# A change to a kernel

A Trainium2 kernel in raw Bass. Each change is traced through the code before it is run; then its result is given, and at the end why.

## The inputs

From the reference program:

~~~python
kernel_name = 'mk_decoder_postln_d1_seqx_r8_75a005'
~~~

The reference program's inputs, by name, type and shape:

~~~text
x: float32 [32, 64, 256]
ctx_2048: float32 [32, 64, 256]
L0_attn_Wq: float32 [256, 2048]
L0_attn_bq: float32 [2048]
L0_attn_Wc: float32 [256, 1]
L0_attn_bc: float32 [1]
L0_attn_Wk: float32 [256, 128]
L0_attn_bk: float32 [128]
L0_attn_Wv: float32 [256, 128]
L0_attn_bv: float32 [128]
L0_attn_Wlk: float32 [256, 2048]
L0_attn_blk: float32 [2048]
L0_attn_Wlv: float32 [256, 2048]
L0_attn_blv: float32 [2048]
L0_attn_qn_w: float32 [128]
L0_attn_kn_w: float32 [128]
L0_attn_sink_k: float32 [16, 128]
L0_attn_sink_v: float32 [16, 128]
L0_attn_Wo: float32 [2048, 256]
L0_attn_bo: float32 [256]
L0_xattn_Wh: float32 [2, 128, 128]
L0_xattn_wg_w: float32 [256, 256]
L0_xattn_wo_w: float32 [256, 256]
L0_xattn_gn_gamma: float32 [256]
L0_xattn_gn_beta: float32 [256]
L0_ffn_Wr: float32 [8, 256]
L0_ffn_Wg: float32 [8, 176, 256]
L0_ffn_Wu: float32 [8, 176, 256]
L0_ffn_Wd: float32 [8, 256, 176]
L0_ffn_Wsg: float32 [352, 256]
L0_ffn_Wsu: float32 [352, 256]
L0_ffn_Wsd: float32 [256, 352]
~~~

## The kernel

This version passes the check below. Parts that the changes do not touch are left out, as marked.

~~~python
from contextlib import ExitStack
import numpy as np
import concourse.bass as bass
from concourse import mybir
F32 = mybir.dt.float32
F32R = mybir.dt.float32r
BF16 = mybir.dt.bfloat16
U32 = mybir.dt.uint32
I32 = mybir.dt.int32
ALU = mybir.AluOpType
ACT = mybir.ActivationFunctionType
AX_X = mybir.AxisListType.X
P = 128
B, S, D = 32, 64, 256
TOK = B * S
TILES = TOK // P
KD = D // P
NH, HD = 16, 128
G = 4
ST = NH // G
STEPS = TILES * ST
GW = G * HD
BLK = 16
NC = S // BLK
NE_ = B * NC
# ... lines 26 to 31 left out
RH = D // HD
NE, EF, SF = 8, 176, 352
# ... lines 34 to 36 left out
CH = 4
CHUNKS = TILES // CH
CT = CH * P
PARTS = 3
# ... lines 41 to 47 stand in the diff
CW_BANKS = (4, 5, 6, 7, 0, 2, 1, 4)
EH = EF // 2
# ... lines 50 to 55 left out
XD = D + 2
# ... lines 57 to 64 left out
def wait(eng, sem, value):
    if not (isinstance(value, int) and value <= 0):
        eng.wait_ge(sem, value)
def carry(nc, stats):
    nc.vector.tensor_copy(stats[:, 101:102], stats[:, 0:1])
def program(nc, a, out, scratch):
    with ExitStack() as ctx:
        def sb(name, shape, dt=F32):
# ... lines 73 to 85 stand in the diff
            "rot_c": sb("rot_c", [P, 2, HD]),
            "rot_s": sb("rot_s", [P, 2, ROT]),
            "ckT": sb("ckT", [P, NE_]),
            "sink_rows": sb("sink_rows", [P, D]),
            "stats": sb("stats", [P, 128]),
            "w_parts": sb("w_parts", [P, CT], BF16),
            "wds_raw": sb("wds_raw", [P, 2, D]),
# ... lines 93 to 100 stand in the diff
        mem["routed_rows"] = routed_rows
        mem["cleared"] = ctx.enter_context(nc.semaphore("cleared"))
        mem["bo_loaded"] = ctx.enter_context(nc.semaphore("bo_loaded"))
        mem["sinks_placed"] = ctx.enter_context(nc.semaphore("sinks_placed"))
        mem["scattered"] = [ctx.enter_context(nc.semaphore(f"scattered{f}")) for f in range(CHUNKS)]
        mem["first_sent"] = [[ctx.enter_context(nc.semaphore(f"first_sent{i}{t}")) for t in range(CH)] for i in range(2)]
# ... lines 107 to 120 stand in the diff
def prologue(nc, a, scratch, mem, banks):
    w_split, wo, ident = mem["w_split"], mem["wo"], mem["ident"]
    arena = mem["arena"]
    prod = mem["qk_bias"][:, :, :].rearrange("p i n -> p (i n)")
    raw = [arena[:, 0:4096], arena[:, 4096:8192], arena[:, 0:4096]]
# ... lines 126 to 128 left out
    late = arena[:, KEPT0:ARENA]
# ... lines 130 to 146 left out
    bv_c = late[:, 2528:2529]
    bc_b = late[:, 2529:2530]
    logit = late[:, 2530:2546]
    weight = late[:, 2546:2562]
    one = [late[:, 2562 + i:2563 + i] for i in range(6)]
    mask = late[:, 2568:2568 + G * NK]
# ... lines 153 to 159 stand in the diff
            mem["used"].append(handle.num)
            return handle
# ... lines 162 to 181 left out
        def _(sp):
            sp.dma_start(x_blk, a["x"].rearrange("(e r) d -> e r d", r=BLK)).then_inc(loaded_blk, 16)
            sp.dma_start(x_t, a["xT"].rearrange("(k p) n -> p k n", p=P)[:, :, 0:P]).then_inc(x_loaded, 16)
            sp.dma_start(wo[:, :, :], a["Wo"].rearrange("(h p) n -> p h n", p=P)).then_inc(loaded_wo, 16)
# ... lines 186 to 193 left out
            for g in range(ST):
                for i, name in enumerate(("bq", "blk")):
                    sp.dma_start(mem["qk_bias"][:, i, g * GW:(g + 1) * GW],
                                 a[name][:, g * GW:(g + 1) * GW].partition_broadcast(P)).then_inc(mem["bias_loaded"][min(g, 1)], 16)
        @block.scalar
        def _(act):
            act.dma_start(wc_b, a["Wc"].partition_broadcast(P)).then_inc(loaded_blk, 16)
            act.dma_start(bc_b, a["bc"].partition_broadcast(P)).then_inc(loaded_blk, 16)
            for dst, src in ((sink_vT, a["sink_vT"]), (blvT, a["blvT"])):
                act.dma_start(dst, src).then_inc(loaded_sink, 16)
            act.dma_start(ident[:, :], a["ident"]).then_inc(ident_loaded, 16)
            act.dma_start(whT, a["WhT"].rearrange("h e d -> e h d")).then_inc(whT_loaded, 16)
            def high(i, k):
                src, hi, _ = halves_of(i, k)
                nc.scalar.activation(hi, src, ACT.Copy).then_inc(split_hi, 1)
# ... lines 209 to 216 stand in the diff
                             (wv6, a["Wv"].rearrange("(k p) n -> p k n", p=P)),
                             (bk_b, a["bk"].partition_broadcast(P)), (bv_c, a["bvT"])):
                act.dma_start(dst, src).then_inc(loaded_entry_w, 16)
            for dst, src in ((cos_e, a["cos_entry"]), (sin_e, a["sin_entry"]),
                             (cos_t, a["cos_token"]), (sin_t, a["sin_token"]),
                             (norm_w[:, 0, :], a["qn_w"].partition_broadcast(P)),
                             (norm_w[:, 1, :], a["kn_w"].partition_broadcast(P)), (mask, a["mask"])):
                act.dma_start(dst, src).then_inc(loaded_const, 16)
# ... lines 225 to 231 left out
            nc.scalar.activation(entryT, banks[0][:, 0:KD * P].rearrange("p (k e) -> p k e", k=KD),
                                 ACT.Copy).then_inc(entryT_copied, 1)
            act.wait_ge(cv_raw, 1)
            nc.scalar.activation(cvT, banks[2][:, 0:P], ACT.Identity, bias=bv_c).then_inc(cvT_done, 1)
            for i in (0, 2):
                act.wait_ge(cw_ready, i + 1)
                nc.scalar.activation(cw[:, 2 * i * D:2 * (i + 1) * D], banks[CW_BANKS[i]][:, :], ACT.Copy,
                                     scale=0.5).then_inc(cw_by_act, 1)
            act.wait_ge(loaded_raw[2], 16)
            high(2, 0)
            for i in (4, 6):
                act.wait_ge(cw_ready, i + 1)
                nc.scalar.activation(cw[:, 2 * i * D:2 * (i + 1) * D], banks[CW_BANKS[i]][:, :], ACT.Copy,
                                     scale=0.5).then_inc(cw_by_act, 1)
        @block.gpsimd
        def _(pool):
# ... lines 248 to 254 left out
            pool.dma_start(mem["sink_rows"][SINK0 + NH:SINK0 + SINKS, :], a["bo"]).then_inc(bo_loaded, 16)
# ... lines 256 to 258 left out
            nc.gpsimd.tensor_scalar(sink_l[:, SINK0:SINK0 + (lw + 1) * (NH - 1) + 1:lw + 1], sink_vT, 0.5, None,
                                    ALU.mult).then_inc(pool_own, 1)
            pool.wait_ge(pool_own, 5)
            nc.gpsimd.tensor_scalar(sink_l[:, lw - 1::lw], blvT, 0.5, None, ALU.mult).then_inc(sink_l_ready, 1)
            pool.wait_ge(x_loaded, 16)
            nc.gpsimd.tensor_copy(mem["x_parts"][:, 0], x_t).then_inc(pool_own, 1)
# ... lines 265 to 267 left out
            nc.gpsimd.tensor_scalar(one[1], one[0], 1.0 / HD, RMS_EPS, ALU.mult, ALU.add).then_inc(pool_own, 1)
# ... lines 269 to 271 left out
        def _(dve):
# ... lines 273 to 291 left out
            def low(i, k):
                src, hi, lo = halves_of(i, k)
# ... lines 294 to 301 left out
                nc.vector.scalar_tensor_tensor(out=mem["rot_c"][:, i, :], in0=cos_t, scalar=float(HD) ** 0.5,
                                               in1=norm_w[:, i, :], op0=ALU.mult, op1=ALU.mult)
# ... lines 304 to 338 left out
            nc.vector.tensor_tensor(rows, banks[3][SINK0:SINK0 + SINKS, 0:D], rows, ALU.add).then_inc(sink_rows_done, 1)
# ... lines 340 to 345 left out
        def _(pe):
# ... lines 347 to 373 left out
            for i in range(NH // 2):
# ... lines 375 to 378 left out
                nc.tensor.matmul(banks[CW_BANKS[i]][:, :], cvT, wo[:, 2 * i:2 * i + 2, :], start=True, stop=True).then_inc(cw_ready, 1)
            pe.wait_ge(sink_rows_done, 1)
            pe.wait_ge(ck_ready, 1)
            nc.tensor.transpose(banks[3][:, D:D + P], ck_rot, ident[:, :]).then_inc(ck_turned, 1)
# ... lines 383 to 390 left out
def store_cw(eng, scratch, mem, half):
# ... lines 392 to 394 left out
    for c in range(NC):
        eng.dma_start(to[c, :, cols, :], cw[c::NC, cols, :]).then_inc(mem["cw_stored"], 16)
def attention(nc, a, scratch, mem, banks):
    cursor = [0]
    def carve(n):
        cursor[0] += n
        return mem["arena"][:, cursor[0] - n:cursor[0]]
    wv_raw = mem["arena"][:, 0:KD * NH * HD].rearrange("p (k n) -> p k n", k=KD)
    v_sb = [carve(GW) for _ in range(ST)]
# ... lines 404 to 414 stand in the diff
    rot_part = carve(2 * G * ROT)
# ... lines 416 to 428 stand in the diff
    ss, inv = stats[:, 8:16], stats[:, 16:24]
    mx, sums, rsums = stats[:, 24:32], stats[:, 32:40], stats[:, 40:48]
# ... lines 431 to 433 left out
    bank_q, bank_k, bank_v, bank_t0, bank_t1, bank_s, bank_p, bank_o = banks
    with ExitStack() as ctx:
        def sem(name):
            handle = ctx.enter_context(nc.semaphore(name))
            mem["used"].append(handle.num)
            return handle
        q_proj, k_proj, v_proj = sem("q_proj"), sem("k_proj"), sem("v_proj")
        q_biased, k_biased, v_copied = sem("q_biased"), sem("k_biased"), sem("v_copied")
        summed_sq, ms_ready, inv_ready = sem("summed_sq"), sem("ms_ready"), sem("inv_ready")
        cos_part, sin_part, rotated, normed = sem("cos_part"), sem("sin_part"), sem("rotated"), sem("normed")
        q_turned, k_turned, qT_copied, kT_copied = sem("q_turned"), sem("k_turned"), sem("qT_copied"), sem("kT_copied")
        ck_placed, scored, maxed, s_shifted = sem("ck_placed"), sem("scored"), sem("maxed"), sem("s_shifted")
        exped, e_summed, e_recip, probs = sem("exped"), sem("e_summed"), sem("e_recip"), sem("probs")
        p_turned, pT_copied, ctx_ready, ctx_copied = sem("p_turned"), sem("pT_copied"), sem("ctx_ready"), sem("ctx_copied")
        x_loaded, res_loaded, cw_loaded = sem("x_loaded"), sem("res_loaded"), sem("cw_loaded")
        x_high, x_split = sem("x_high"), sem("x_split")
        pc_turned, pcT_copied, o_ready = sem("pc_turned"), sem("pcT_copied"), sem("o_ready")
# ... lines 451 to 456 stand in the diff
        def has(s0, g, lag):
            return not isinstance(s0, int) or 0 <= s0 + g - lag < STEPS
        def tiles(eng, tile):
            tile(0, 0)
            tile(1, ST)
            with eng.Fori(2, TILES) as t:
# ... lines 463 to 465 left out
        def _(sp):
# ... lines 467 to 469 left out
            def at(view, t):
                return view[t] if isinstance(t, int) else view[bass.ds(t, 1)][0]
            def tokens(t):
                wait(sp, x_split, t - 1)
                sp.dma_start(x_t, at(xT, t)).then_inc(x_loaded, 16)
            def rest(t):
                wait(sp, h_summed, t)
# ... lines 477 to 505 stand in the diff
                wait(pe, free, s)
                n = 0
                for k in range(KD):
                    for xs, part in ((x_hi, 0), (x_lo, 0), (x_hi, 1)):
                        last = nc.tensor.matmul(bank[:, :], xs[:, k, :], w_split[:, i, part, k, g * GW:(g + 1) * GW],
# ... lines 511 to 513 left out
            def tile(t, s0):
                for g in range(ST):
                    s = s0 + g
                    if isinstance(t, int) and t == 0 and g == 2:
# ... lines 518 to 540 stand in the diff
                            nc.tensor.matmul(bank_o[:, 0:D], pcT, cw_t, start=False, stop=False)
                            nc.tensor.matmul(bank_o[:, 0:D], sinkT[SINK0:SINK0 + SINKS, :],
                                             mem["sink_rows"][SINK0:SINK0 + SINKS, :], start=False,
                                             stop=True).then_inc(o_ready, 1)
                    if has(s0, g, 3):
# ... lines 546 to 552 left out
                        if g == 2:
                            nc.tensor.transpose(bank_p[0:PC + NH, 256:256 + P], p_comp, ident[:, :]).then_inc(pc_turned, 1)
                    if has(s0, g, 2):
                        wait(pe, s_shifted, s - 2)
                        wait(pe, kT_copied, s - 1)
                        wait(pe, qT_copied, s - 1)
# ... lines 559 to 570 left out
                    if has(s0, g, 3):
                        wait(pe, pT_copied, s - 2)
                        wait(pe, v_copied, s - 2)
                        wait(pe, qT_copied, min(s - 1, STEPS) if isinstance(s, int) else s - 1)
# ... lines 575 to 584 left out
            pe.wait_ge(kT_copied, STEPS)
            keep_running(nc, mem, bank_t1, 55)
        @block.scalar
        def _(act):
            def tile(t, s0):
# ... lines 590 to 602 stand in the diff
                            wait(act, pc_turned, t)
                        wait(act, ctx_ready, s - 3)
                        if isinstance(t, int) and t == 0 and g == 3:
                            act.wait_ge(zeroed, 5)
                        src = bank_p[:, 0:256].rearrange("p (a q) -> p a q", a=2)
# ... lines 608 to 612 left out
                        if g == 2:
                            wait(act, o_ready, t - 1)
                            for b in range(2):
                                nc.scalar.activation(pcT[b * PC:(b + 1) * PC, b * S:(b + 1) * S],
                                                     bank_p[0:PC, 256 + b * S:256 + (b + 1) * S], ACT.Copy)
                            nc.scalar.activation(sinkT[SINK0:SINK0 + NH, :], bank_p[PC:PC + NH, 256:256 + P],
                                                 ACT.Copy).then_inc(pcT_copied, 1)
                    if has(s0, g, 2):
                        wait(act, s_shifted, s - 1)
# ... lines 622 to 628 stand in the diff
                        for h in range(2 * G):
                            if h == G:
                                wait(act, k_biased, s + 1)
                            last = nc.scalar.activation(squares[:, h * HD:(h + 1) * HD], qk_b[:, h * HD:(h + 1) * HD], ACT.Square,
                                                        accum_out=ss[:, h:h + 1])
# ... lines 634 to 639 stand in the diff
        def _(dve):
            nc.vector.memset(pT, 0.0).then_inc(zeroed, 1)
            nc.vector.memset(pcT, 0.0).then_inc(zeroed, 1)
            nc.vector.memset(sinkT[SINK0:P, :], 1.0).then_inc(zeroed, 1)
            def wv_down(k, c0, c1):
                return nc.vector.tensor_tensor(w_split[:, 2, 1, k, c0:c1], wv_raw[:, k, c0:c1],
                                               w_split[:, 2, 0, k, c0:c1].bitcast(F32), ALU.subtract).then_inc(wv_split, 1)
            wv_down(0, 0, NH * HD)
            def split(t):
                wait(dve, x_loaded, t * 16)
                wait(dve, v_proj, t * ST)
                nc.vector.tensor_copy(x_hi, x_t).then_inc(x_high, 1)
                wait(dve, x_high, t)
                nc.vector.tensor_tensor(x_lo, x_t, x_hi.bitcast(F32), ALU.subtract).then_inc(x_split, 1)
            def tile(t, s0):
                for g in range(ST):
# ... lines 656 to 658 left out
                    if has(s0, g, 1):
                        r = rot[(g + 1) % 2]
                        wait(dve, cos_part, s)
                        wait(dve, sin_part, s)
                        rr = heads(r, 2 * G)[:, :, 0:ROT]
                        nc.vector.tensor_tensor(rr, rr, heads(rot_part, 2 * G), ALU.add).then_inc(rotated, 1)
# ... lines 665 to 670 stand in the diff
                        wait(dve, h_stats, t)
                        carry(nc, stats)
                        nc.vector.bn_aggr(mv, bn).then_inc(h_mv, 1)
                    if has(s0, g, 2):
# ... lines 675 to 681 left out
                        nc.vector.tensor_tensor(shifted[:, :, S:NK], sc[:, :, S:NK], over(mx[:, G:2 * G], NC + 1),
                                                ALU.subtract).then_inc(s_shifted, 1)
                    if has(s0, g, 0):
                        if isinstance(t, int) and t == 0 and g < 2:
                            dve.wait_ge(bias_loaded[g], 32 if g == 0 else 32 * (ST - 1))
                        wait(dve, summed_sq, s)
                        wait(dve, sin_part, s)
# ... lines 689 to 694 left out
                    if has(s0, g, 2):
# ... lines 696 to 703 left out
                        nc.vector.tensor_tensor(heads(p_loc, G), e_sb[:, :, 0:S], over(rsums[:, 0:G], S), ALU.mult)
                        if gg == 0:
                            wait(dve, pc_turned, t)
                        nc.vector.tensor_tensor(p_comp[:, gg * G * NC:(gg + 1) * G * NC].rearrange("p (h c) -> p h c", h=G),
# ... lines 708 to 713 stand in the diff
                                                ALU.add).then_inc(k_biased, 1)
                        wait(dve, k_turned, s - 1)
                        wait(dve, q_biased, s + 1)
                        wait(dve, k_biased, s + 1)
                        nc.vector.tensor_tensor(
                            rot[g % 2].rearrange("p (i h d) -> p i h d", i=2, h=G),
                            qk_b.rearrange("p (i h d) -> p i h d", i=2, h=G),
                            mem["rot_c"][:, :, :].unsqueeze(2).to_broadcast([P, 2, G, HD]), ALU.mult).then_inc(cos_part, 1)
# ... lines 722 to 730 stand in the diff
        @block.gpsimd
        def _(pool):
            pool.dma_start(ctx_sink := p_comp[:, 0:NH], a["sink_kT"]).then_inc(sinks_placed, 16)
            pool.wait_ge(sinks_placed, 16)
            for k in range(ST):
                for b in range(2):
                    nc.gpsimd.tensor_copy(kT[k][:, :, b, NK - 1:NK], ctx_sink[:, k * G:(k + 1) * G].unsqueeze(2)).then_inc(zeroed, 1)
            def tile(t, s0):
                for g in range(ST):
                    s = s0 + g
                    if has(s0, g, 1):
                        wait(pool, scored, s - ST)
# ... lines 743 to 745 left out
                        src = qk_b.rearrange("p (i h d) -> p i h d", i=2, h=G)
# ... lines 747 to 752 left out
                        last.then_inc(sin_part, 1)
                        wait(pool, inv_ready, s - 1)
                        wait(pool, summed_sq, s)
# ... lines 756 to 762 left out
                        nc.gpsimd.tensor_tensor(r, r, over(inv, HD), ALU.mult).then_inc(normed, 1)
                    if g == ST - 1 and has(s0, 0, ST):
                        rsqrt_var(t - 1)
                    if has(s0, g, 1):
                        gg = (g + ST - 1) % ST
                        tt = t if g else t - 1
                        src = (ckT_at(tt)).rearrange("p (b c) -> p b c", b=2)
# ... lines 770 to 772 left out
            def ckT_at(t):
                return mem["ckT"][:, t * 2 * NC:(t + 1) * 2 * NC] if isinstance(t, int) else mem["ckT"][:, bass.ds(t * (2 * NC), 2 * NC)]
            def rsqrt_var(t):
                wait(pool, h_mv, t + 1)
                nc.gpsimd.tensor_tensor(var_eps, mv[:, 1:2], ln_eps, ALU.add).then_inc(var_ready, 1)
                wait(pool, var_ready, t + 1)
# ... lines 779 to 785 stand in the diff
    mixT = low[:, 0:RH * P].rearrange("p (h q) -> p h q", h=RH)
    cursor = [RH * P]
    def carve(n):
        cursor[0] += n
        assert cursor[0] <= ARENA - 2 * TILES * D
# ... lines 791 to 797 stand in the diff
    assert cursor[0] <= FFN_KEPT0
    raw = raw_weights(mem)
    wd_raw = mem["wo"][0:EH, :, :]
    wds_raw = [mem["wds_raw"][:, 0, :], mem["wds_raw"][:, 1, :], mem["sink_rows"][:, :]]
    gu, wd, wds, _ = ffn_weights(mem)
    wo_w, gamma, beta, wr, before = ffn_small(mem)
# ... lines 804 to 806 left out
    with ExitStack() as ctx:
        def sem(name):
            return ctx.enter_context(nc.semaphore(name))
        cT_loaded = [sem(f"cT_loaded{i}") for i in range(2)]
        xg_ready, v_ready, xg_copied, v_stored = sem("xg_ready"), sem("v_ready"), sem("xg_copied"), sem("v_stored")
# ... lines 812 to 815 left out
        wd_hi_ready, wds_high, small_loaded = sem("wd_hi_ready"), sem("wds_high"), sem("small_loaded")
# ... lines 817 to 827 left out
        def _(sp):
            cTv = a["ctxT"].rearrange("(h p) n -> p h n", p=P)
            def load(t0, n):
                sp.dma_start(cT[t0 // RING % 2][:, :, t0 % RING * P:(t0 % RING + n) * P],
                             cTv[:, :, t0 * P:(t0 + n) * P]).then_inc(cT_loaded[t0 // RING % 2], 16)
# ... lines 833 to 841 left out
            sp.wait_ge(v_ready, RING)
            load(2 * RING, RING)
            for k in range(KD):
                sp.wait_ge(ffn_lo, 2 * (k + 1))
                load_raw(sp, a, mem, "upT", k)
            sp.wait_ge(v_ready, 2 * RING)
# ... lines 848 to 866 stand in the diff
                        pe.wait_ge(mem["ctx_loaded"], 16)
                    else:
                        pe.wait_ge(cT_loaded[t // RING % 2], 16 * (t // (2 * RING) + 1))
                    for h in range(RH):
                        last = nc.tensor.matmul(b_xg[i][:, D + h * P:D + (h + 1) * P], gram[:, h, :], buffer(t)[:, h, :],
# ... lines 872 to 877 stand in the diff
                    last.then_inc(v_ready, 1)
                if t > 0:
                    wait(pe, xg_copied, t)
                    for b in range(2):
                        for h in range(RH):
# ... lines 883 to 886 left out
            nc.tensor.matmul(b_s[0:S, 0:RH * S], zero[:, 0:S], zero[:, 0:RH * S], start=False, stop=True).then_inc(s_closed, 1)
            keep_running(nc, mem, psum[:, 4 * 512:5 * 512], 60)
        @block.scalar
        def _(act):
            for t in range(TILES):
                kind, q = quarter.get(t, (None, 0))
                if kind in ("gate", "up"):
# ... lines 894 to 899 stand in the diff
            act.wait_ge(mix_ready, 1)
            for h in range(RH):
                for b in range(2):
                    nc.scalar.activation(mixT[b * S:(b + 1) * S, h, b * S:(b + 1) * S], mix[0:S, h * S:(h + 1) * S], ACT.Copy)
        @block.vector
        def _(dve):
            nc.vector.memset(mixT, 0.0).then_inc(zeroed, 1)
            nc.vector.memset(zero, 0.0).then_inc(zeroed, 1)
            for t in range(TILES):
                wait(dve, v_ready, t + 1)
                nc.vector.tensor_copy(v_all[:, t, :], b_v[t % 2]).then_inc(v_stored, 1)
                kind, q = quarter.get(t, (None, 0))
                if kind == "down":
                    dve.wait_ge(wd_loaded, 32)
                    nc.vector.tensor_copy(quarter_of(kind, 0, q), quarter_of(kind, None, q)).then_inc(wd_hi_ready, 1)
                elif kind is not None:
                    dve.wait_ge(ffn_hi, q + 1 + 4 * (kind == "up"))
                    nc.vector.tensor_tensor(quarter_of(kind, 1, q), quarter_of(kind, None, q),
                                            quarter_of(kind, 0, q).bitcast(F32), ALU.subtract).then_inc(ffn_lo, 1)
            dve.wait_ge(s_closed, 1)
            dve.wait_ge(decay_loaded, 16)
            nc.vector.tensor_tensor(mix[0:S, :], b_s[0:S, 0:RH * S], decay[0:S, :], ALU.mult).then_inc(decayed, 1)
# ... lines 922 to 926 left out
            dve.wait_ge(v_stored, TILES)
# ... lines 928 to 947 left out
RING = 4
# ... lines 949 to 962 left out
def feed_forward(nc, a, mem, psum, out, routed_rows, y_rows, f32r):
    arena, x1, ident, stats = mem["arena"], mem["x1"], mem["ident"], mem["stats"]
    x1_row = mem["x1_row"]
# ... lines 966 to 970 left out
    cursor = [RH * P]
    def carve(n):
        cursor[0] += n
        assert cursor[0] <= FFN_KEPT0
        return low[:, cursor[0] - n:cursor[0]]
# ... lines 976 to 985 left out
    wo_w, gamma, beta, wr, before = ffn_small(mem)
# ... lines 987 to 999 left out
    wg = mem["wg"]
# ... lines 1001 to 1029 left out
    which, row = arena[:, m0 + 800:m0 + 800 + NBLK], arena[:, m0 + 840:m0 + 840 + NBLK]
# ... lines 1031 to 1052 left out
    with ExitStack() as ctx:
        def sem(name):
            return ctx.enter_context(nc.semaphore(name))
# ... lines 1056 to 1080 left out
        def has(b):
            return 0 <= b < NBLK
# ... lines 1083 to 1112 left out
        def _(pe):
# ... lines 1114 to 1155 left out
            def count(f):
# ... lines 1157 to 1165 left out
                src = seen if f else zero[:, 0:NE]
# ... lines 1167 to 1356 left out
        def _(act):
# ... lines 1358 to 1459 left out
            def h_high(b):
                act.wait_ge(h_turned, b + 1)
                wait(act, y_done, b - 1)
                nc.scalar.activation(hh[b % 2], b_h[b % 2], ACT.Copy).then_inc(hh_ready, 1)
            def keep(b):
                act.wait_ge(y_done, b + 1)
                if b >= YS:
                    act.wait_ge(y_sent[b % YS], 16 * (b // YS))
                nc.scalar.activation(ys[b % YS], b_y[b % 2], ACT.Identity, scale=xs[b % XS][:, D + 1:D + 2]).then_inc(ys_ready, 1)
# ... lines 1469 to 1485 left out
            for q in range(CHUNKS):
                act.wait_ge(t_bias, q + 1)
                norm(lambda t: x1[:, q * CH + t, :], lambda t: x1[:, q * CH + t, :], norm_o if q % 2 else norm_h,
                     CH if q < CHUNKS - 1 else CH // 2).then_inc(t_normed, 1)
        @block.vector
        def _(dve):
# ... lines 1492 to 1500 left out
            def moments(srcs, buffers, stats_sem, mv_sem, neg_sem, n):
# ... lines 1502 to 1511 left out
                nc.vector.tensor_scalar(neg.unsqueeze(2), mv[:, :, 0:1], -1.0, None, ALU.mult).then_inc(neg_sem, 1)
            def moments_o(f):
                dve.wait_ge(o_ready, f + 1)
                wait(dve, o_bias, f)
                o = b_f[f % 2].rearrange("p (h t e) -> p h t e", h=RH, t=CH)
                moments(lambda t: o[:, :, t, :], norm_o, o_stats, o_mv, o_neg, f + 1)
            def gate_n(f):
                dve.wait_ge(n_scaled, f + 1)
                dve.wait_ge(gate_stored, f + 1)
                nc.vector.tensor_tensor(turned[f % 2], turned[f % 2], gateT[:, f * CH * D:(f + 1) * CH * D], ALU.mult).then_inc(wy_ready, 1)
# ... lines 1522 to 1527 stand in the diff
                moments(lambda t: y[f % 2][:, t * D:(t + 1) * D], norm_h, h_stats, h_mv, h_neg, f + 1)
            def top(f):
# ... lines 1530 to 1532 left out
                nc.vector.tensor_tensor(score, lg, over(smax, NE), ALU.subtract).then_inc(less, 1)
# ... lines 1534 to 1809 left out
def constants():
# ... lines 1811 to 1829 left out
    before = (np.arange(NE)[None] < np.arange(NE)[:, None]).astype(np.float32).reshape(1, -1)
# ... lines 1831 to 1833 left out
def kernel(**inputs):
# ... lines 1835 to 1864 left out
    scratch = nc.dram_tensor("cw_scratch", (NE_ * NH, D), F32, kind="Internal").ap()
# ... lines 1866 to 1868 left out
~~~

## The check

Each version is built for the chip and then run in the instruction-level simulator with its race detector on. The run must end, and the outputs must be finite and agree with the reference within bounds. A version can fail by a data race, a semaphore race, a deadlock, NaN or inf, wrong values, a read of memory that it has not written, or a refusal by the build. The simulator fills memory that was never written with NaN and refuses most reads of bytes that still belong to an earlier tile.

## Change 1, to the kernel above

~~~diff
--- before.py
+++ after.py
@@ -41,7 +41,7 @@
 RMS_EPS = 1e-6
 LN_EPS = 1e-5
 GN_EPS = 1e-3
-KEPT0 = 9728
+KEPT0 = 9600
 ARENA = KEPT0 + 2848
 SCALE = float(HD) ** -0.5
 CW_AGAIN = NH // 2 - 1
@@ -73,13 +73,9 @@
             return ctx.enter_context(nc.sbuf_tensor(name, shape, dt))
         mem = {
             "w_split": sb("w_split", [P, 3, 2, KD, NH * HD], F32R),
-            "wo": sb("wo", [P, NH, D]),
-            "x1_row": sb("x1", [P, TILES, XD]),
             "arena": sb("arena", [P, ARENA]),
             "x_parts": sb("x_parts", [P, 2, KD, P], F32R),
             "gram": sb("gram", [P, RH, HD]),
-            "wh": sb("wh", [P, RH, HD]),
-            "wg": sb("wg", [P, KD, D]),
             "ident": sb("ident", [P, P]),
             "identb": sb("identb", [P, P], BF16),
             "maskb": sb("maskb", [P, G * NK], BF16),
@@ -93,8 +89,8 @@
         }
         routed_rows = nc.dram_tensor("routed_rows", (ROWS, XD), F32, kind="Internal").ap()
         y_rows = nc.dram_tensor("y_rows", (2 * TOK + ROWS, D), F32, kind="Internal").ap()
-        mem["x1"] = mem["x1_row"][:, :, 0:D]
-        mem["x1_flat"] = mem["x1_row"][:, :, :].rearrange("p t d -> p (t d)")[:, 0:TILES * D]
+        mem["x1_rows"] = nc.dram_tensor("x1_rows", (TILES, P, D), F32, kind="Internal").ap()
+        mem["x1_slots"] = mem["arena"][:, TILES * D:2 * TILES * D].rearrange("p (t d) -> p t d", t=TILES)
         psum = ctx.enter_context(nc.psum_tensor("psum", [P, 8 * 512], F32))
         banks = [psum[:, i * 512:(i + 1) * 512] for i in range(8)]
         mem["used"] = []
@@ -107,14 +103,27 @@
         mem["y_sent"] = [ctx.enter_context(nc.semaphore(f"y_sent{i}")) for i in range(YS)]
         mem["cw_stored"] = ctx.enter_context(nc.semaphore("cw_stored"))
         mem["wg_loaded"] = ctx.enter_context(nc.semaphore("wg_loaded"))
+        mem["wh_loaded"] = ctx.enter_context(nc.semaphore("wh_loaded"))
+        mem["x1_stored"] = ctx.enter_context(nc.semaphore("x1_stored"))
+        mem["x1_back"] = [ctx.enter_context(nc.semaphore(f"x1_back{q}")) for q in range(CHUNKS)]
+        mem["x1_loaded"] = [ctx.enter_context(nc.semaphore(f"x1_loaded{q}")) for q in range(CHUNKS)]
         mem["wv_loaded"] = ctx.enter_context(nc.semaphore("wv_loaded"))
         mem["ctx_loaded"] = ctx.enter_context(nc.semaphore("ctx_loaded"))
         mem["raw_loaded"] = ctx.enter_context(nc.semaphore("raw_loaded"))
         mem["bias_loaded"] = [ctx.enter_context(nc.semaphore(f"bias_loaded{i}")) for i in range(2)]
         with nc.sbuf_tensor("qk_bias", [P, 2, NH * HD], F32) as qk_bias:
             mem["qk_bias"] = qk_bias
-            prologue(nc, a, scratch, mem, banks)
-            attention(nc, a, scratch, mem, banks)
+            with nc.sbuf_tensor("wo_raw", [P, NH, D], F32, side="right") as wo, \
+                    nc.sbuf_tensor("x_block", [P, TILES * D], F32, side="right") as x_block:
+                mem["wo"], mem["x1_flat"] = wo, x_block[:, :]
+                prologue(nc, a, scratch, mem, banks)
+            with nc.sbuf_tensor("wo_parts", [P, 2, NH, D], F32R, side="right") as wo_parts, \
+                    nc.sbuf_tensor("ctx_parts", [P, 2, GW], F32R, side="right") as ctx_parts:
+                mem["wo_parts"], mem["ctx_parts"] = wo_parts, ctx_parts
+                attention(nc, a, scratch, mem, banks)
+            for name, shape in (("wo", [P, NH, D]), ("x1_row", [P, TILES, XD]), ("wg", [P, KD, D])):
+                mem[name] = ctx.enter_context(nc.sbuf_tensor(name, shape, F32, side="right"))
+            mem["x1"] = mem["x1_row"][:, :, 0:D]
             mixing(nc, a, mem, psum)
         with nc.sbuf_tensor("ffn_parts", [P, 2 * NH * HD], F32R) as ffn_parts:
             feed_forward(nc, a, mem, psum, out, routed_rows, y_rows, ffn_parts)
@@ -153,7 +162,7 @@
     lw = SINK0 + SINKS
     sink_l = spare[:, 0:NH * lw]
     x_t = first_ctx(mem)
-    whT = mem["wg"][:, 0, :].rearrange("p (h d) -> p h d", h=RH)
+    whT = late[:, 0:256].rearrange("p (h d) -> p h d", h=RH)
     with ExitStack() as ctx:
         def sem(name):
             handle = ctx.enter_context(nc.semaphore(name))
@@ -209,8 +218,6 @@
             act.wait_ge(gram_ready, 1)
             nc.scalar.activation(mem["gram"][:, :, :], banks[2][:, 0:RH * HD].rearrange("p (h e) -> p h e", h=RH),
                                  ACT.Copy).then_inc(gram_copied, 1)
-            act.dma_start(mem["wh"][:, :, :], a["Wh"].rearrange("h d e -> d h e")).then_inc(mem["wg_loaded"], 16)
-            act.dma_start(mem["wg"][:, :, :], a["wg_w"].rearrange("(k p) n -> p k n", p=P)).then_inc(mem["wg_loaded"], 16)
             act.wait_ge(w_logits, 1)
             nc.scalar.activation(weight, logit, ACT.Exp).then_inc(w_exp, 1)
             for dst, src in ((wk6, a["Wk"].rearrange("(k p) n -> p k n", p=P)),
@@ -404,11 +411,12 @@
     shifted = heads(carve(G * NK), G)
     e_sb = heads(carve(G * NK), G)
     p_loc = carve(G * S)
-    ctxT = carve(GW)
     cw_t = carve(D)
     x_res = carve(D)
     h_sb = carve(D)
-    assert cursor[0] >= KD * NH * HD
+    x_t = carve(D).rearrange("p (k n) -> p k n", k=KD)
+    assert cursor[0] <= KD * NH * HD
+    cursor[0] = KD * NH * HD
     qk_b = carve(2 * GW)
     squares = carve(2 * GW)
     rot = [carve(2 * GW), carve(2 * GW)]
@@ -416,13 +424,15 @@
     qT = carve(GW)
     p_comp = carve(PC + NH)
     pcT = carve(P)
-    x_t = carve(D).rearrange("p (k n) -> p k n", k=KD)
     assert cursor[0] <= KEPT0
     cursor[0] = KEPT0
     pT = carve(GW).rearrange("p (h q) -> p h q", h=G)
     kT = [carve(G * 2 * NK).rearrange("p (h b k) -> p h b k", h=G, b=2) for _ in range(ST)]
     sinkT = carve(P)
-    w_split, wo, x1, ident = mem["w_split"], mem["wo"], mem["x1"], mem["ident"]
+    w_split, ident = mem["w_split"], mem["ident"]
+    wo, wo_hi, wo_lo = mem["wo"], mem["wo_parts"][:, 0], mem["wo_parts"][:, 1]
+    ctx_hi, ctx_lo = mem["ctx_parts"][:, 0], mem["ctx_parts"][:, 1]
+    slots = mem["x1_slots"]
     x_hi, x_lo = mem["x_parts"][:, 0], mem["x_parts"][:, 1]
     stats = mem["stats"]
     neg_half = stats[:, 0:8]
@@ -451,6 +461,7 @@
         h_summed, h_stats, h_mv, rstd_ready, x1_ready = sem("h_summed"), sem("h_stats"), sem("h_mv"), sem("rstd_ready"), sem("x1_ready")
         var_ready = sem("var_ready")
         zeroed, sinks_placed = sem("zeroed"), mem["sinks_placed"]
+        wo_high, wo_split, ctx_split, x1_stored = sem("wo_high"), sem("wo_split"), sem("ctx_split"), mem["x1_stored"]
         wv_high, wv_split = sem("wv_high"), sem("wv_split")
         bias_loaded = mem["bias_loaded"]
         block = ctx.enter_context(nc.Block())
@@ -477,29 +488,51 @@
                 sp.dma_start(x_res, at(xr, t)).then_inc(res_loaded, 16)
                 wait(sp, o_ready, t)
                 sp.dma_start(cw_t, at(cwr, t)).then_inc(cw_loaded, 16)
+            def keep(t):
+                wait(sp, x1_ready, t)
+                dst = mem["x1_rows"][t - 1] if isinstance(t, int) else mem["x1_rows"][bass.ds(t - 1, 1)][0]
+                src = slots[:, TILES - 1, :] if isinstance(t, int) and t == TILES else h_sb
+                sp.dma_start(dst, src).then_inc(x1_stored, 16)
+            def back(q, n=RING):
+                sp.wait_ge(x1_stored, 16 * (q * RING + n))
+                sp.dma_start(slots[:, q * RING:q * RING + n, :],
+                             mem["x1_rows"][q * RING:q * RING + n].rearrange("t p d -> p t d")).then_inc(mem["x1_back"][q], 16)
             rows_of = mem["routed_rows"].rearrange("(t p r) d -> t p r d", p=P, r=8)
             nothing = mem["wds_raw"][:, :, :].rearrange("p i d -> p (i d)")[:, 0:XD].unsqueeze(1).to_broadcast([P, 8, XD])
             def clear(t):
                 sp.dma_start(at(rows_of, t), nothing).then_inc(mem["cleared"], 16)
-            tokens(1)
             store_cw(sp, scratch, mem, 0)
             store_cw(sp, scratch, mem, 1)
             sp.wait_ge(mem["cw_stored"], 16 * 2 * NC)
             sp.wait_ge(wv_split, 3)
+            tokens(1)
             rest(0)
             clear(0)
             with sp.Fori(1, TILES - 1) as t:
                 tokens(t + 1)
                 rest(t)
+                keep(t)
                 clear(t)
             for t in range(TILES - 1, ROWS // (8 * P)):
                 clear(t)
             rest(TILES - 1)
+            keep(TILES - 1)
             sp.dma_start(first_ctx(mem), a["ctxT"].rearrange("(h p) n -> p h n", p=P)[:, :, 0:P]).then_inc(mem["ctx_loaded"], 16)
             sp.wait_ge(q_biased, STEPS)
             sp.wait_ge(k_biased, STEPS)
             for k in range(KD):
                 load_raw(sp, a, mem, "gateT", k)
+            sp.wait_ge(summed_sq, STEPS)
+            back(1)
+            sp.wait_ge(sin_part, STEPS)
+            sp.wait_ge(cos_part, STEPS)
+            back(0)
+            sp.dma_start(mem["rot_c"][:, :, :], a["Wh"].rearrange("h d e -> d h e")).then_inc(mem["wh_loaded"], 16)
+            sp.wait_ge(k_turned, STEPS - 1)
+            back(2)
+            sp.wait_ge(k_turned, STEPS)
+            back(3, RING - 1)
+            keep(TILES)
         @block.tensor
         def _(pe):
             def project(s, g, i, bank, free, done):
@@ -518,23 +551,26 @@
                         keep_running(nc, mem, bank_o, 45)
                     if has(s0, g, 2):
                         wait(pe, normed, s - 1)
-                        wait(pe, ctx_copied, s - 3)
                         wait(pe, kT_copied, s - 2)
                         src = rot[g % 2]
-                        for j in range(G):
-                            last = nc.tensor.transpose(bank_t0[:, j * P:(j + 1) * P], src[:, j * HD:(j + 1) * HD], ident[:, :])
-                        last.then_inc(q_turned, 1)
                         for j in range(G):
                             last = nc.tensor.transpose(bank_t1[:, j * P:(j + 1) * P],
                                                        src[:, GW + j * HD:GW + (j + 1) * HD], ident[:, :])
                         last.then_inc(k_turned, 1)
+                        wait(pe, ctx_split, s - 3)
+                        for j in range(G):
+                            last = nc.tensor.transpose(bank_t0[:, j * P:(j + 1) * P], src[:, j * HD:(j + 1) * HD], ident[:, :])
+                        last.then_inc(q_turned, 1)
                     if has(s0, g, 4):
-                        wait(pe, ctx_copied, s - 3)
+                        wait(pe, ctx_split, s - 3)
+                        if isinstance(t, int) and t == 1:
+                            pe.wait_ge(wo_split, g + 1)
                         if g == 0:
                             wait(pe, h_summed, t - 1)
                         for j in range(G):
-                            nc.tensor.matmul(bank_o[:, 0:D], ctxT[:, j * P:(j + 1) * P], wo[:, g * G + j, :],
-                                             start=g == 0 and j == 0, stop=False)
+                            for m, (c, w) in enumerate(((ctx_hi, wo_hi), (ctx_hi, wo_lo), (ctx_lo, wo_hi))):
+                                nc.tensor.matmul(bank_o[:, 0:D], c[:, j * P:(j + 1) * P], w[:, g * G + j, :],
+                                                 start=g == 0 and j == 0 and m == 0, stop=False)
                         if g == ST - 1:
                             wait(pe, pcT_copied, t)
                             wait(pe, cw_loaded, t * 16)
@@ -590,13 +626,13 @@
                 for g in range(ST):
                     s = s0 + g
                     if has(s0, g, 2):
-                        wait(act, q_turned, s - 1)
+                        wait(act, k_turned, s - 1)
                         wait(act, scored, s - 2)
-                        nc.scalar.activation(qT, bank_t0[:, :], ACT.Copy).then_inc(qT_copied, 1)
-                        wait(act, k_turned, s - 1)
                         nc.scalar.activation(kT[(g + 2) % ST][:, :, :, 0:S],
                                              bank_t1[:, :].rearrange("p (h b k) -> p h b k", h=G, b=2),
                                              ACT.Copy).then_inc(kT_copied, 1)
+                        wait(act, q_turned, s - 1)
+                        nc.scalar.activation(qT, bank_t0[:, :], ACT.Copy).then_inc(qT_copied, 1)
                     if has(s0, g, 3):
                         wait(act, p_turned, s - 2)
                         if g == 2:
@@ -622,7 +658,7 @@
                         nc.scalar.activation(e_sb, shifted, ACT.Exp, scale=SCALE).then_inc(exped, 1)
                     if has(s0, g, 3):
                         wait(act, ctx_ready, s - 2)
-                        nc.scalar.activation(ctxT, bank_t0[:, :], ACT.Copy, scale=0.5).then_inc(ctx_copied, 1)
+                        nc.scalar.activation(ctx_hi, bank_t0[:, :], ACT.Copy, scale=0.5).then_inc(ctx_copied, 1)
                     if has(s0, g, 0):
                         wait(act, q_biased, s + 1)
                         wait(act, ms_ready, s)
@@ -634,6 +670,10 @@
                         last.then_inc(summed_sq, 1)
                         wait(act, v_proj, s + 1)
                         nc.scalar.activation(v_sb[g], bank_v[:, :], ACT.Copy).then_inc(v_copied, 1)
+                        if isinstance(s, int) and 1 <= s <= ST:
+                            if s == 1:
+                                act.wait_ge(mem["cw_stored"], 16 * 2 * NC)
+                            nc.scalar.activation(wo_hi[:, (s - 1) * G:s * G, :], wo[:, (s - 1) * G:s * G, :], ACT.Copy).then_inc(wo_high, 1)
             nc.scalar.activation(w_split[:, 2, 0, 1, :], wv_raw[:, 1, :], ACT.Copy).then_inc(wv_high, 1)
             tiles(act, tile)
         @block.vector
@@ -665,6 +705,7 @@
                     if g == ST - 1 and has(s0, 0, ST):
                         wait(dve, o_ready, t)
                         wait(dve, res_loaded, t * 16)
+                        wait(dve, x1_stored, (t - 1) * 16)
                         nc.vector.tensor_tensor(h_sb, bank_o[:, 0:D], x_res, ALU.add).then_inc(h_summed, 1)
                         wait(dve, h_summed, t)
                         nc.vector.bn_stats(bn, h_sb).then_inc(h_stats, 1)
@@ -708,6 +749,10 @@
                                                 e_sb[:, :, S:S + NC], over(rsums[:, G:2 * G], NC), ALU.mult)
                         nc.vector.tensor_tensor(p_comp[:, PC + gg * G:PC + (gg + 1) * G].unsqueeze(2), e_sb[:, :, NK - 1:NK],
                                                 rsums[:, G:2 * G].unsqueeze(2), ALU.mult).then_inc(probs, 1)
+                    if has(s0, g, 3):
+                        wait(dve, ctx_copied, s - 2)
+                        nc.vector.scalar_tensor_tensor(out=ctx_lo, in0=bank_t0[:, :], scalar=0.5, in1=ctx_hi.bitcast(F32),
+                                                       op0=ALU.mult, op1=ALU.subtract).then_inc(ctx_split, 1)
                     if has(s0, g, 0):
                         wait(dve, k_proj, s + 1)
                         nc.vector.tensor_tensor(qk_b[:, GW:2 * GW], bank_k[:, :], mem["qk_bias"][:, 1, g * GW:(g + 1) * GW],
@@ -722,9 +767,17 @@
                         if isinstance(t, int) and t == 0 and g == 0:
                             wv_down(1, GW, NH * HD)
                             dve.wait_ge(wv_split, 3)
+                        if isinstance(s, int) and ST - 1 <= s < 2 * ST - 1:
+                            i = s - ST + 1
+                            dve.wait_ge(wo_high, i + 1)
+                            nc.vector.tensor_tensor(wo_lo[:, i * G:(i + 1) * G, :], wo[:, i * G:(i + 1) * G, :],
+                                                    wo_hi[:, i * G:(i + 1) * G, :].bitcast(F32), ALU.subtract).then_inc(wo_split, 1)
                     if g == ST - 1 and has(s0, 0, ST):
                         wait(dve, rstd_ready, t)
-                        dst = x1[:, t - 1, :] if isinstance(t, int) else x1[:, bass.ds(t - 1, 1), :].squeeze(1)
+                        dst = h_sb
+                        if isinstance(t, int) and t == TILES:
+                            dve.wait_ge(k_turned, STEPS)
+                            dst = slots[:, TILES - 1, :]
                         nc.vector.tensor_scalar(dst, h_sb, mv[:, 0:1], rstd, ALU.subtract, ALU.mult).then_inc(x1_ready, 1)
             tiles(dve, tile)
             wait(dve, x1_ready, TILES)
@@ -779,7 +832,7 @@
                 nc.gpsimd.tensor_tensor(rstd, var_eps, neg_half[:, 0:1], ALU.pow).then_inc(rstd_ready, 1)
             tiles(pool, tile)
 def mixing(nc, a, mem, psum):
-    arena, x1, ident = mem["arena"], mem["x1"], mem["ident"]
+    arena, x1, ident = mem["arena"], mem["x1_slots"], mem["ident"]
     v_all = arena[:, 0:TILES * D].rearrange("p (t d) -> p t d", t=TILES)
     x1T = arena[:, TILES * D:2 * TILES * D].rearrange("p (t d) -> p t d", t=TILES)
     low = arena[:, 2 * TILES * D:ARENA]
@@ -791,7 +844,7 @@
         return low[:, cursor[0] - n:cursor[0]]
     gT = [carve(D) for _ in range(2)]
     cT = [carve(RING * D).rearrange("p (h n) -> p h n", h=RH) for _ in range(2)]
-    gram, wh = mem["gram"], mem["wh"]
+    gram, wh = mem["gram"], mem["rot_c"]
     decay = carve(RH * S)
     mix = carve(RH * S)
     zero = carve(P).bitcast(BF16)
@@ -848,19 +901,26 @@
             load(3 * RING, RING)
             sp.dma_start(decay[0:S, :], a["decay"]).then_inc(decay_loaded, 16)
             for dst, src in ((wo_w, a["wo_w"].rearrange("(k p) n -> p k n", p=P)), *[(gb[:, k:k + 1], a[name][:, k * P:(k + 1) * P].rearrange("o p -> p o"))
-                               for gb, name in ((gamma, "gn_gamma"), (beta, "gn_beta")) for k in range(KD)], (wr, a["WrT"].rearrange("(k p) e -> p k e", p=P)),
-                             (before, a["before"].partition_broadcast(P))):
+                               for gb, name in ((gamma, "gn_gamma"), (beta, "gn_beta")) for k in range(KD)], (wr, a["WrT"].rearrange("(k p) e -> p k e", p=P))):
                 sp.dma_start(dst, src).then_inc(small_loaded, 16)
-            sp.wait_ge(small_loaded, 16 * 7)
+            sp.dma_start(mem["wg"][:, :, :], a["wg_w"].rearrange("(k p) n -> p k n", p=P)).then_inc(small_loaded, 16)
+            sp.wait_ge(mem["x1_stored"], 16 * TILES)
+            for q in range(CHUNKS):
+                sp.dma_start(mem["x1"][:, q * CH:(q + 1) * CH, :],
+                             mem["x1_rows"][q * CH:(q + 1) * CH].rearrange("t p d -> p t d")).then_inc(mem["x1_loaded"][q], 16)
+            sp.wait_ge(v_ready, TILES)
+            sp.dma_start(before, a["before"].partition_broadcast(P)).then_inc(small_loaded, 16)
+            sp.wait_ge(small_loaded, 16 * 8)
         @block.tensor
         def _(pe):
-            pe.wait_ge(mem["wg_loaded"], 32)
             pe.wait_ge(zeroed, 2)
             nc.tensor.matmul(b_s[0:S, 0:RH * S], zero[:, 0:S], zero[:, 0:RH * S], start=True, stop=False)
             for t in range(TILES + 1):
                 i = t % 2
                 if t < TILES:
                     wait(pe, xg_copied, t - 1)
+                    if t % RING == 0:
+                        pe.wait_ge(mem["x1_back"][t // RING], 16)
                     for k in range(KD):
                         nc.tensor.transpose(b_xg[i][:, k * P:(k + 1) * P], x1[:, t, k * P:(k + 1) * P], ident[:, :])
                     if t == 0:
@@ -872,6 +932,8 @@
                                                 start=True, stop=True)
                     last.then_inc(xg_ready, 1)
                     wait(pe, v_stored, t - 1)
+                    if t == 0:
+                        pe.wait_ge(mem["wh_loaded"], 16)
                     for h in range(RH):
                         last = nc.tensor.matmul(b_v[i][:, h * HD:(h + 1) * HD], buffer(t)[:, h, :], wh[:, h, :],
                                                 start=True, stop=True)
@@ -894,6 +956,8 @@
                     act.wait_ge(raw_loaded, 16 * KD * (1 if kind == "gate" else 2))
                     nc.scalar.activation(quarter_of(kind, 0, q), quarter_of(kind, None, q), ACT.Copy).then_inc(ffn_hi, 1)
                 wait(act, xg_ready, t + 1)
+                if t == TILES - 1:
+                    act.wait_ge(mem["x1_stored"], 16 * TILES)
                 nc.scalar.activation(x1T[:, t, :], b_xg[t % 2][:, 0:D], ACT.Copy)
                 wait(act, s_added, t - 1)
                 nc.scalar.activation(gT[t % 2], b_xg[t % 2][:, D:2 * D], ACT.Copy).then_inc(xg_copied, 1)
@@ -1522,6 +1586,7 @@
             def moments_h(f):
                 dve.wait_ge(mixed, f + 1)
                 dve.wait_ge(n_turned, f + 1)
+                dve.wait_ge(mem["x1_loaded"][f], 16)
                 nc.vector.tensor_tensor(tok(y[f % 2]), tok(b_f[f % 2]), four(x1, f), ALU.add).then_inc(h_ready, 1)
                 dve.wait_ge(h_ready, f + 1)
                 wait(dve, h_bias, f)
~~~

### Trace

1. The diff in order.
- `KEPT0` goes from 9728 to 9600, and the arena shrinks with it.
- `wo`, `x1`, `wh` and `wg` leave the permanent set. `x1_rows` (DRAM) and `x1_slots` (arena 4096..8192) appear.
- New semaphores: `wh_loaded`, `x1_stored`, `x1_back[q]`, `x1_loaded[q]`. Scoped right-side tensors hold `wo_raw`/`x_block`, then `wo_parts`/`ctx_parts`, then `wo`/`x1_row`/`wg`.
- Prologue: `whT` moves to `late[:, 0:256]`, and the `wh`/`wg` loads go.
- Attention: `x_t` moves below 4096, `ctxT` becomes `ctx_hi`/`ctx_lo`, and `wo_hi`/`wo_lo` are added.
- SP: `keep`, `back`, a later `tokens(1)`, and a `Wh` load into `rot_c`.
- PE: k transposes now precede q transposes, with `ctx_split` waits and three output matmuls per head.
- ACT: the kT copy comes before the qT copy; `ctx_hi` and `wo_hi` are written.
- DVE: `x1_stored` wait, `ctx_lo`, `wo_lo`, and x1 written to `h_sb` or slot 15.
- Mixing: reads slots, takes `wh` from `rot_c`, loads `wg`, `x1` and `before`. `moments_h` gains an `x1_loaded` wait.

2. Arena offsets. The low part is 2048 (`v_sb`) + `shifted` + `e_sb` + 256 (`p_loc`) + 4·256. With NK about 69 this is about 3880, under 4096. Then `qk_b` is 4096..5120, `squares` 5120..6144, `rot[0]` 6144..7168 and `rot[1]` 7168..8192. Slot t starts at 4096 + 256t. So chunk 0 lies on `qk_b`, chunk 1 on `squares`, chunk 2 on `rot[0]`, and chunk 3 on `rot[1]`. The old tail included `x_t` (256 words) and fitted 9728, so without it the tail fits 9600.

3. Does `wo_parts` destroy `wo` before it is split? On the right side, `wo_raw` (16 KiB) is topmost and `x_block` (16 KiB) lies below it, if allocation descends. `wo_parts` (32 KiB) then puts part 0 on `x_block` and part 1 exactly on `wo_raw`. `wo_hi` overwrites what was `x1_flat`; ACT first waits for `cw_stored` 16·2·NC, which ends the reads by `store_cw`. `wo_lo` is written in place element by element after `wo_high` i+1. PE waits for `wo_split` g+1 at t = 1, its first use. This closes on the printed lines.

4. Output path. ACT writes `ctx_hi` from `bank_t0` and increments `ctx_copied`. DVE waits for `ctx_copied` s-2, reads the bank and `ctx_hi`, and increments `ctx_split`. PE waits for `ctx_split` s-3 before q transposes overwrite `bank_t0` and before the matmuls read the parts. At s = 5 it waits for 2, the context of step 1, which is the one used. For ACT to overwrite `ctx_hi` in iteration s, it waits for `ctx_ready` s-2, issued by PE after the output matmuls of that iteration. Counts agree.

5. The transpose order affects every user of `k_turned`. Previously q transposes came first, so `k_turned` covered all reads of `rot`. Now:
`last.then_inc(k_turned, 1)`, `wait(pe, ctx_split, s - 3)`, then the q transposes reading `src[:, j * HD:(j + 1) * HD]`, then `q_turned`.
The increment therefore fires before the q half of the same `rot` buffer is read.

6. Does DVE's cosine write still have an order? It writes `rot[g % 2]` for step s after `wait(dve, k_turned, s - 1)`, which alone no longer covers the q reads of step s-2. Earlier in that iteration DVE produces `s_shifted` count s-1 from the scores of step s-2. PE issues those scores only after `wait(pe, qT_copied, s - 1)`, and ACT's qT copy waits for `q_turned` s-1. The direct `scored` wait is in left-out lines, but `s_shifted` depends on those scores. For s = 10: q of step 8 is turned, copied and scored before `rot[0]` is rewritten. This looks closed by another chain.

7. Is the same true for SP's reloads? `back(1)` waits for `summed_sq` 64, which ends the Square writes into `squares`. `back(0)` waits for `sin_part` 64 and `cos_part` 64 besides; all three readers of `qk_b` are done. The `Wh` load into `rot_c` follows the last `cos_part`, so it is ordered too.

8. `back(2)` follows `sp.wait_ge(k_turned, STEPS - 1)`, that is 63. The 63rd increment belongs to step 62, issued at s = 64, g = 0, with `src = rot[0]`. At that point PE has read words 6656..7168 only. It then waits for `ctx_split` 61 and reads 6144..6656 for q. `back(2)` writes slots 8..11, words 6144..7168. Can its inner wait help? It asks `x1_stored` for 16·12 = 192, long met by then. `cos_part` 64 comes in iteration 63, where the chain of step 6 covers q only through step 61. SP waits for no `q_turned`, `qT_copied` or `scored` count of step 62. So the DMA write and four PE transposes touch `rot[0]`'s q half unordered.

9. `back(3, RING - 1)` follows `k_turned` 64, from s = 65, with `rot[1]`. It writes slots 12..14, words 7168..7936, while q transposes read 7168..7680. Its `x1_stored` requirement is 16·15 = 240, supplied by `keep(15)`. That depends on `x1_ready` 15, made in iteration 63, so again it does not order q of step 63. The same gap appears a second time. DVE's final slot 15 is words 7936..8192, in the k half of `rot[1]`, and `k_turned` 64 does cover that.

10. Shared `x1_stored`: can two stores mix counts? DVE waits for (t-1)·16 before `h_summed` t, so the next store is issued only after the previous one landed. The counts are sound. Mixing waits for `x1_back[q]` before each chunk; for slot 15, the block boundary follows `x1_ready` 16. ACT waits for `x1_stored` 256 before overwriting slot 15 with `x1T`.

11. `whT` in `late` may meet other prologue views; those lines are left out. The Trainium skill's "DMA: Bandwidth & Descriptors" page gives only the completion semaphore as ordering for a kernel's DMAs, and says a DMA engine does not itself wait. SP's issue after `k_turned` thus has nothing else to delay it behind PE's q reads.

12. Weighing: no cycle of waits appears, and the values would be sound if the reload came late. The missing order at `back(2)` exists on every schedule and is met first, before `back(3)`. The forecast is a data race on `rot[0]`'s q half, between the SP reload and PE's transposes of step 62.

Verdict before the run: it fails with a data race (chance of passing: 7 in 100).

### Result

The version failed with a data race.

~~~text
RaceCondition: Single-core race (core 0)
WRITE(arena) without proper synchronization with prior op READ(arena) which is PE instruction #3495, but this WRITE is only synchronized with PE instructions through #3494. The current op is SDMA packets on HWDGE queue of SP (qSPDynamicHW) engines 0,1,2,3,4,5,6,7,8,9,10,11,12,13,14,15 (#107 on engine 0).
Prior Instruction I-1243 :  PE Matmult wait:S[ctx_split]>=61 out=[dt.float32@psum_set+1536:[[4096, 128], [1, 128]]] in=[dt.float32@ident_set:[[128, 128], [1, 128]], dt.float32@arena_set+6144:[[12448, 128], [1, 128]]] start_tensor_calc=True stop_tensor_calc=True is_transpose=True tile_size=(128, 128) tile_position=(0, 0) 
Current Instruction I-448 :  SP DMACopy wait:S[x1_stored]>=192 out=[dt.float32@arena_set+6144:[[12448, 128], [256, 4], [1, 256]]] in=[dt.float32@x1_rows_set+262144:[[256, 128], [32768, 4], [1, 256]]] queue=qSPDynamicHW mode=Copy oob_is_err=True cce_op=AluOpType.bypass single_packet=False ant_dge_precooked=True  update:S[x1_back2]+=16
~~~

## Trying a fix

Step 8 found it: I-448 is `back(2)` (`x1_stored` >= 192, words from 6144), and PE #3495, waiting for `ctx_split` >= 61, is the first q transpose after `k_turned` 63. Step 9 gives the twin at `back(3, RING - 1)`. Both reloads need the matching `q_turned` count.

~~~diff
--- before.py
+++ after.py
@@ -529,7 +529,7 @@
             back(0)
             sp.dma_start(mem["rot_c"][:, :, :], a["Wh"].rearrange("h d e -> d h e")).then_inc(mem["wh_loaded"], 16)
-            sp.wait_ge(k_turned, STEPS - 1)
+            sp.wait_ge(q_turned, STEPS - 1)
             back(2)
-            sp.wait_ge(k_turned, STEPS)
+            sp.wait_ge(q_turned, STEPS)
             back(3, RING - 1)
             keep(TILES)
~~~

PE issues the k transposes first, so `q_turned` 63 and 64 cover both halves of `rot[0]` and `rot[1]`. The counts are reached at s = 64 and 65, and they need only `ctx_split` 61 and 62, which wait for no reload; no cycle arises. DVE's slot 15 lies in the k half and keeps its wait. The remaining risk is a fault in `mixing` or `feed_forward`, where the failed run had not arrived; the printed counts there agree, including `small_loaded` 8. Chance of passing: 84 in 100.

The patched version passed the check.

The pass confirms that the race on `rot[0]` is gone and that no later fault shows; the patched version was not run on a chip. The patch cures the fault. The new waits rest on more than `ctx_split`: as for `k_turned`, PE first waits for `normed` and `kT_copied`, and neither adds a cycle. No run tested the second changed wait, at `back(3, RING - 1)`, alone. Given up is the overlap of the reloads with the q transposes, also for slots 10, 11 and 14, which lie in k halves and needed only `k_turned`. The printed code shows no further place to mend.

## Why change 1 failed

A DMA write must be ordered after another engine's last read of its bytes, by a wait on an increment that follows that read or by a chain of such waits. The message shows that need, and the Trainium skill's "TensorE: Matmul & The Clock Gate" page says that matmuls complete in program order, so the count on the last transposes covers those before them.

Before the change q was turned before k, so `k_turned` covered both halves, and no reload of x1 went into `rot`.

A chip is exposed too, since engines meet only through semaphores; q could be turned from x1 rows.

The trace in hindsight. Step 8 decided it, and step 5 supplied its ground, the order of the two groups of transposes. The gap that step 9 names is not in the message; the patched version closes it as well, but no run showed it separately. Step 6 leaned on an indirect chain because the direct `scored` wait is left out, and step 11 left the new `whT` place open. The patched version keeps both, and its pass settles them for the checker. The stacking of right-side tensors in step 3 was assumed, and the pass agrees with it.

To carry over. When two groups of reads of one buffer are swapped on an engine, recheck every wait on the semaphore of the group that used to come last, above all a new DMA that reuses the whole buffer. The wait must reach, directly or through a chain of waits, an increment that follows the last read in the new order.
